# A change to a kernel

A Trainium2 kernel in raw Bass. Each change is traced through the code before it is run; then its result is given, and at the end why.

## The inputs

The reference program's inputs, by name, type and shape:

~~~text
x: float32 [8, 512, 256]
ctx_1024: float32 [8, 512, 256]
mask_BxS2_bf1: bool [8, 512]
L0_attn_W_q: float32 [256, 256]
L0_attn_W_k: float32 [256, 256]
L0_attn_W_v: float32 [256, 256]
L0_attn_W_g: float32 [256, 256]
L0_attn_W_o: float32 [256, 256]
L0_attn_log_decay: float32 [256]
L0_xattn_Wq: float32 [256, 1024]
L0_xattn_bq: float32 [1024]
L0_xattn_Wk: float32 [256, 1024]
L0_xattn_bk: float32 [1024]
L0_xattn_Wv: float32 [256, 1024]
L0_xattn_bv: float32 [1024]
L0_xattn_Wo: float32 [1024, 256]
L0_xattn_bo: float32 [256]
L0_ffn_fast_b: float32 [16, 16]
L0_ffn_w_fc: float32 [1024, 256]
L0_ffn_w_proj: float32 [256, 1024]
L0_ffn_u: float32 [1024, 16]
L0_ffn_v: float32 [16, 256]
L0_ffn_gate: float32 []
~~~

## The kernel

This version passes the check below. Parts that the changes do not touch are left out, as marked.

~~~python
from contextlib import ExitStack
import concourse.bass as bass
from concourse import mybir
ACT = mybir.ActivationFunctionType
ALU = mybir.AluOpType
AX = mybir.AxisListType
F32 = mybir.dt.float32
F32R = mybir.dt.float32r
F16 = mybir.dt.float16
BF16 = mybir.dt.bfloat16
U8 = mybir.dt.uint8
P = 128
B, T, D = 8, 512, 256
DK = D // P
NT = T // P
# ... lines 16 to 18 left out
PAIRS = HEADS // 2
HALF = PAIRS // 2
# ... lines 21 to 47 left out
def decoder_layer(nc, a, out):
    x1_dram = nc.dram_tensor("x1_scratch", [D, B * T], F32, kind="Internal").ap()
    y2_dram = nc.dram_tensor("y2_scratch", [D, B * T], F32, kind="Internal").ap()
    with ExitStack() as whole:
        def sb(ctx, name, shape, dt):
            return ctx.enter_context(nc.sbuf_tensor(name, shape, dt))
        def sem(name):
            return whole.enter_context(nc.semaphore(name))
# ... lines 56 to 66 left out
        ps = whole.enter_context(nc.psum_tensor("ps", [P, 8, T], F32))
# ... lines 68 to 70 left out
        with ExitStack() as attention:
# ... lines 72 to 78 left out
            with ExitStack() as ctx:
                ca = cross_attention_phase(block, ctx, sb, sem, a, c, ps, x1_dram, y2_dram, la, f)
        ffn_phase(block, f, ca, c, sem, y2_dram, out)
class Tail:
    pass
class FeedForward:
    RH = 4
    def __init__(self, ctx, sb, named_sem, c, ps):
        def sem(name):
            return named_sem("c_" + name)
# ... lines 89 to 91 left out
        self.y3, self.sq3 = (sb(ctx, n, [P, DK, T], F32) for n in ("y3", "sq3"))
        self.est2, self.inv2, self.rs2, self.y3_sum = (sb(ctx, n, [P, T], F32) for n in ("est2", "inv2", "rs2", "y3_sum"))
        self.tern = sb(ctx, "tern_r", [P, HK, D], F32R)
        y2_odd, x2_odd = (sb(ctx, n, [P, DK, T], F32) for n in ("y2_odd", "x2_odd"))
        self.w_hi = sb(ctx, "wfc_hi", [P, DK, HID], F32R)
        self.w_lo = sb(ctx, "wfc_lo", [P, DK, HID], F32R)
        y2_even, x2_even = (sb(ctx, n, [P, DK, T], F32) for n in ("y2_even", "x2_even"))
        self.y2, self.x2 = (y2_even, y2_odd), (x2_even, x2_odd)
        with ExitStack() as first:
            self.first_sum, self.first_rs = (sb(first, n, [P, T], F32) for n in ("first_sum", "first_rs"))
            self.first_sq = sb(first, "first_sq", [P, DK, T], F32)
        self.first_est, self.first_inv = self.first_sq[:, 0], self.first_sq[:, 1]
        self.x_hi, self.x_lo = zip(*((sb(ctx, "cx_hi" + n, [P, DK, T], F32R), sb(ctx, "cx_lo" + n, [P, DK, T], F32R))
# ... lines 105 to 115 stand in the diff
        self.sq2_out, self.sq2_sum_out, self.var2_ps, self.est2_out, self.rs2_out, self.x2_out, self.x_split = sems(
            "sq2_out", "sq2_sum_out", "var2_ps", "est2_out", "rs2_out", "x2_out", "x_split")
        self.h_ps, self.relu_out, self.hi_out, self.rr_out, self.lo_out, self.p_ps, self.y3_out = sems(
            "h_ps", "relu_out", "hi_out", "rr_out", "lo_out", "p_ps", "y3_out")
        self.HIDDEN = [ps[:, i, :] for i in (3, 6, 1, 2)]
        self.STAT2_FIRST, self.STAT2, self.STAT3 = ps[:, 3, :], ps[:, 0, :], ps[:, 5, :]
        self.OUT = (ps[:, 4, :], ps[:, 7, :])
    def stat2(self, b):
        return self.STAT2_FIRST if isinstance(b, int) and b == 0 else self.STAT2
    def squares2(self, b):
        return (self.first_sq, self.first_sum) if isinstance(b, int) and b == 0 else (self.sq2, self.sq2_sum)
    def norm2(self, b):
# ... lines 128 to 135 left out
    def weights_lo(self, dve, k):
        dve.wait_ge(self.w_round, k + 1)
        dve.tensor_tensor(self.w_lo[:, k], self.c["wfc"][:, k], f32(self.w_hi[:, k]), ALU.subtract).then_inc(
            self.w_split, 1)
    def ternary(self, pool):
        pool.tensor_copy(self.tern[:], self.c["tern"][:]).then_inc(self.tern_out, 1)
# ... lines 142 to 161 left out
    def sum_squares2(self, dve, b, first):
# ... lines 163 to 165 left out
        sq, total = self.squares2(b)
        dve.tensor_tensor(total[:], sq[:, 0], sq[:, 1], ALU.add).then_inc(self.sq2_sum_out, 1)
# ... lines 168 to 171 left out
    def inverse_root(self, dve, stat, norm, est_out, rs_out, b):
        est, inv, rs = norm
        dve.wait_ge(est_out, 3 * b + 3)
        dve.scalar_tensor_tensor(out=rs, in0=stat, scalar=self.c["eps"][:, 0:1], in1=inv, op0=ALU.add,
                                 op1=ALU.mult).then_inc(rs_out, 1)
        dve.wait_ge(rs_out, 2 * b + 1)
        dve.scalar_tensor_tensor(out=rs, in0=rs, scalar=-3.0, in1=est, op0=ALU.add,
# ... lines 179 to 192 left out
    def split2_lo(self, dve, b, par):
        dve.wait_ge(self.x_split, 2 * b + 1)
        dve.tensor_tensor(self.x_lo[par][:], self.x2[par][:], f32(self.x_hi[par][:]), ALU.subtract).then_inc(
            self.x_split, 1)
def linear_attention_phase(block, ctx, sb, named_sem, a, c, ps, x1_dram):
    def sem(name):
        return named_sem("a_" + name)
# ... lines 200 to 256 left out
    est_out, rs_out, x1_out, stored = sem("est_out"), sem("rs_out"), sem("x1_out"), sem("stored")
# ... lines 258 to 264 left out
    def _(sp):
# ... lines 266 to 287 left out
        def load_and_store(b, par):
            sp.wait_ge(y_out, 2 * b - 2)
            sp.dma_start(x[:, par], batch_cols(a["xT"], b)).then_inc(x_in[par], 16)
            if b >= 3:
                sp.wait_ge(x1_out, b - 2)
                sp.dma_start(batch_cols(x1_dram, b - 3), x1[:]).then_inc(stored, 16)
# ... lines 294 to 297 left out
        sp.wait_ge(stored, 16)
        sp.dma_start(c["raw"][:, 0], batch_cols(x1_dram, 0)).then_inc(raw_in, 16)
        sp.wait_ge(x1_out, B - 2)
        sp.dma_start(batch_cols(x1_dram, B - 3), x1[:]).then_inc(stored, 16)
        def store_x1(b):
            sp.wait_ge(x1_out, b + 1)
            sp.dma_start(batch_cols(x1_dram, b), x1[:]).then_inc(stored, 16)
        la.store_x1 = store_x1
    @block.gpsimd
    def _(pool):
        pool.wait_ge(x_in[1], 16)
        for i, w in enumerate(("wq", "wk", "wv")):
# ... lines 310 to 313 left out
            for j in range(CHUNKS):
# ... lines 315 to 317 left out
                pool.tensor_tensor(c[w + "_lo"][part], stage[part], f32(c[w + "_hi"][part]),
                                   ALU.subtract).then_inc(stage_split, 1)
        for k in range(DK):
# ... lines 321 to 323 left out
            pool.tensor_tensor(wfc[:, k], above[:, k], wfc[:, k], ALU.subtract).then_inc(f_step, 1)
# ... lines 325 to 327 left out
            pool.tensor_tensor(c["wfc"][:, k], c["wfc"][:, k], wfc[:, k], ALU.add).then_inc(f_step, 1)
        for k in range(DK):
# ... lines 330 to 332 left out
            pool.tensor_tensor(c["tern"][:, rows], c["tern"][:, rows], wpr[:, rows], ALU.subtract).then_inc(f_step, 1)
# ... lines 334 to 392 left out
    def _(dve):
# ... lines 394 to 396 left out
        def split_x(b, par):
# ... lines 398 to 402 left out
            dve.tensor_tensor(x_lo[:, par], x[:, par], f32(x_hi[:, par]), ALU.subtract).then_inc(x_split, 1)
        def split_weight(i, w, src):
            dve.tensor_copy(w_hi[w][:], src).then_inc(w_split, 1)
            dve.wait_ge(w_split, 2 * i + 1)
            dve.tensor_tensor(w_lo[w][:], src, f32(w_hi[w][:]), ALU.subtract).then_inc(w_split, 1)
# ... lines 408 to 418 left out
        for j in range(5):
            dve.tensor_scalar(nbit[:], bits[:, j, :], -1.0, 1.0, ALU.mult, ALU.add).then_inc(pow_step, 1)
            n += 1
            dve.wait_ge(pow_step, n)
            dve.scalar_tensor_tensor(out=factor[:], in0=bits[:, j, :], scalar=decay[:, j:j + 1],
                                     in1=nbit[:], op0=ALU.mult, op1=ALU.add).then_inc(pow_step, 1)
# ... lines 425 to 432 left out
        def finish_y(b, par):
            for m in range(DK):
# ... lines 435 to 437 left out
                dve.scalar_tensor_tensor(out=y[:, m], in0=x[:, par, m], scalar=2.0, in1=VY[:, m],
                                         op0=ALU.mult, op1=ALU.add).then_inc(y_out, 1)
# ... lines 440 to 442 left out
            dve.tensor_tensor(tile_sum[:], y[:, 0], y[:, 1], ALU.add).then_inc(y_sum_out, 1)
        def sum_squares(b):
            dve.wait_ge(sq_out, b + 1)
            dve.wait_ge(mean_ps, b + 1)
            dve.tensor_tensor(tile_sum[:], sq[:, 0], sq[:, 1], ALU.add).then_inc(sq_sum_out, 1)
        def subtract_mean(b):
# ... lines 449 to 453 left out
            dve.tensor_tensor(dev[:], y[:], mean, ALU.subtract).then_inc(dev_out, 1)
# ... lines 455 to 461 left out
        def root(b):
# ... lines 463 to 465 left out
            dve.scalar_tensor_tensor(out=rs[:], in0=ST, scalar=c["eps"][:, 0:1], in1=inv[:], op0=ALU.add,
                                     op1=ALU.mult).then_inc(rs_out, 1)
            dve.wait_ge(rs_out, 2 * b + 1)
            dve.scalar_tensor_tensor(out=rs[:], in0=rs[:], scalar=-3.0, in1=est[:], op0=ALU.add,
                                     op1=ALU.mult).then_inc(rs_out, 1)
        def scale_x1(b):
            dve.wait_ge(rs_out, 2 * b + 2)
            if not (isinstance(b, int) and b == 0):
                dve.wait_ge(stored, 16 * b)
# ... lines 475 to 481 left out
        def split_gated(b):
# ... lines 483 to 487 left out
            dve.tensor_tensor(og_lo[:], og[:], f32(og_hi[:]), ALU.subtract).then_inc(og_split, 1)
# ... lines 489 to 536 left out
        def sum_out_weights():
            dve.wait_ge(f_abs, 2)
            dve.tensor_reduce(psc[:], wabs[:].rearrange("p k (j n) -> p n (k j)", n=D), AX.X,
                              ALU.add).then_inc(f_sum, 1)
# ... lines 541 to 545 left out
        dve.tensor_tensor(scale[:], wabs[:, 0], wabs[:, 1], ALU.add).then_inc(f_sum, 1)
# ... lines 547 to 555 left out
    def _(pe):
# ... lines 557 to 562 left out
        def project(bank, w, r_hi, r_lo, m):
            return split_matmul(pe, bank, [(w_hi[w][:, k, m * P:(m + 1) * P], w_lo[w][:, k, m * P:(m + 1) * P],
                                            r_hi[:, k], r_lo[:, k]) for k in range(DK)])
        def queries(b, par):
            if not (isinstance(b, int) and b == 0):
                pe.wait_ge(gate_used, b)
            for m in range(DK):
                project(QO[:, m], "M", x_hi[:, par], x_lo[:, par], m).then_inc(qm_ps, 1)
        def outputs(b):
            pe.wait_ge(og_split, 2 * b + 2)
            pe.wait_ge(v_out, 2 * b + 2)
            for m in range(DK):
                project(VY[:, m], "WoT", og_hi, og_lo, m).then_inc(y_ps, 1)
        def gates(b, par):
# ... lines 577 to 579 left out
            for m in range(DK):
                mm = project(G[:, m], "WgT", x_hi[:, par], x_lo[:, par], m)
# ... lines 582 to 683 left out
    la.raw_in, la.vec_in, la.f_step, la.stored, la.stage_split = raw_in, vec_in, f_step, stored, stage_split
    la.qm_ps, la.g_out, la.s_out, la.gate_used, la.y_out, la.rs_out = qm_ps, g_out, s_out, gate_used, y_out, rs_out
    return la
def cross_attention_phase(block, ctx, sb, named_sem, a, c, ps, x1_dram, y2_dram, la, f):
    def sem(name):
        return named_sem("b_" + name)
    ca = Tail()
# ... lines 691 to 693 left out
    att_hi, att_lo = (sb(ctx, "att_" + n, [P, HALF, T], F32R) for n in ("hi", "lo"))
# ... lines 695 to 698 left out
    acc, acc_lo = sb(ctx, "acc", [P, 2, T], F32), sb(ctx, "acc_lo", [P, 2, T], F16)
    acc_hi = sb(ctx, "acc_hi", [P, 2, T], F16)
    prob = sb(ctx, "prob", [P, NT, 2, T], F32)
# ... lines 702 to 709 left out
    mcol = sb(ctx, "mcol", [P, NT], F32)
    sb(ctx, "spare_end", [P, NT, P - 4], F32)
    nmx = sb(ctx, "nmx", [P, 2, NT, 2], F32R)
    ones_r = sb(ctx, "ones_r", [P, P], F32R)
    ones_h = sb(ctx, "ones_h", [P, DH], F16)
    wo = c["wo"]
    wo_sum, wo_mean = (sb(ctx, n, [P, PAIRS], F32) for n in ("wo_sum", "wo_mean"))
    bo = sb(ctx, "bo_centred", [P, DK], F32)
    x_in, ctx_in, mask_in, mcol_in, res_in = (sem(n) for n in ("x_in", "ctx_in", "mask_in", "mcol_in", "res_in"))
    consts, mask_done, mcol_out = sem("consts"), sem("mask_done"), sem("mcol_out")
    x_rounded, x_split, c_rounded, c_split = sem("x_rounded"), sem("x_split"), sem("c_rounded"), sem("c_split")
    q_ps, q_hi_out, q_lo_out = sem("q_ps"), sem("q_hi_out"), sem("q_lo_out")
# ... lines 722 to 728 stand in the diff
    newton, norm_out, att_hi_out, att_out = sem("newton"), sem("norm_out"), sem("att_hi_out"), sem("att_out")
    v_ps, v_out, o_ps, o_out, stored = sem("v_ps"), sem("v_out"), sem("o_ps"), sem("o_out"), sem("stored")
    OWN = (slice(0, DH), slice(DH, P))
    SCORE = (ps[:, 0:2, :], ps[:, 2:4, :])
    SMAX = (ps[:, 4:6, :], ps[:, 6:8, :])
    FIRST_KEY, FIRST_QUERY = (ps[:, 2, :], ps[:, 3, :]), (ps[:, 6, :], ps[:, 0, :])
    FIRST_SMAX = (FIRST_KEY, FIRST_QUERY)
# ... lines 736 to 742 stand in the diff
    def _(sp):
        def load_masks(b):
            sp.dma_start(mask_u8[:], row_of(a["mask"], b).partition_broadcast(P)).then_inc(mask_in, 16)
            cols = a["mask_cols"][b] if isinstance(b, int) else \
                a["mask_cols"][bass.ds(b, 1)].rearrange("b p k -> (b p) k")
            sp.dma_start(mcol_u8[:], cols).then_inc(mcol_in, 16)
        def load_context(b):
            sp.wait_ge(c_split, b)
            sp.dma_start(raw_c, batch_cols(a["cT"], b)).then_inc(ctx_in, 16)
        def load_inputs(b):
            sp.wait_ge(x_split, b)
            sp.dma_start(raw_x, batch_cols(x1_dram, b)).then_inc(x_in, 16)
# ... lines 755 to 758 left out
        def store(b):
            sp.wait_ge(o_out, 4 * b + 4)
            sp.dma_start(batch_cols(y2_dram, b), y2[:]).then_inc(stored, 16)
        def load_residual(b):
            if not (isinstance(b, int) and b == 0):
                sp.wait_ge(stored, 16 * b)
            sp.dma_start(y2[:], batch_cols(x1_dram, b)).then_inc(res_in, 16)
        def load_norm(b):
            sp.wait_ge(stored, 16 * b + 16)
# ... lines 768 to 802 left out
        sp.wait_ge(la.stored, 16 * B)
# ... lines 804 to 809 left out
    def _(pool):
        def add_key_tiles(g, kt, first):
            total = acc[:]
            pool.wait_ge(exp_out, 4 * g + kt + 1)
            if kt == 1:
                if not first:
                    pool.wait_ge(sum_lo_out, g)
                pool.tensor_tensor(total, prob[:, 0], prob[:, 1], ALU.add).then_inc(acc_out, 1)
            else:
                pool.wait_ge(acc_out, 3 * g + kt - 1)
                pool.tensor_tensor(total, total, prob[:, kt], ALU.add).then_inc(acc_out, 1)
        EDGE = 16
        flat, flat_hi = (t[:].rearrange("p h t -> p (h t)") for t in (acc, acc_hi))
        def high_sums(g, first):
            pool.wait_ge(acc_out, 3 * g + 3)
            if not first:
                pool.wait_ge(den_ps, g)
            pool.tensor_tensor(flat_hi[:, :EDGE], flat[:, :EDGE], c["ones_w"][:, :EDGE], ALU.mult).then_inc(sum_hi_out, 1)
            pool.tensor_copy(flat_hi[:, EDGE:], flat[:, EDGE:]).then_inc(sum_hi_out, 1)
        def low_sums(g):
            pool.wait_ge(sum_hi_out, 2 * g + 2)
            pool.tensor_tensor(acc_lo[:], acc[:], acc_hi[:], ALU.subtract).then_inc(sum_lo_out, 1)
        def split_x(b):
            pool.wait_ge(x_rounded, b + 1)
            pool.tensor_tensor(x_lo[:], raw_x, f32(x_hi[:]), ALU.subtract).then_inc(x_split, 1)
        def split_c(b):
            pool.wait_ge(c_rounded, b + 1)
            pool.tensor_tensor(c_lo[:], raw_c, f32(c_hi[:]), ALU.subtract).then_inc(c_split, 1)
        def centre_output_weight(half):
            rows = slice(half * HALF, half * HALF + HALF)
            means = wo_mean[:, rows].rearrange("p (k o) -> p k o", o=1).to_broadcast([P, HALF, D])
            pool.wait_ge(wo_summed, 2)
            pool.tensor_tensor(wo[:, rows], wo[:, rows], means, ALU.subtract).then_inc(wo_centred, 1)
        def split_output_weight(half):
            rows = slice(half * HALF, half * HALF + HALF)
            pool.wait_ge(wo_centred, half + 1)
            pool.tensor_copy(wo_hi[:, rows], wo[:, rows]).then_inc(wo_split, 1)
            pool.wait_ge(wo_split, 2 * half + 1)
            pool.tensor_tensor(wo_lo[:, rows], wo[:, rows], f32(wo_hi[:, rows]), ALU.subtract).then_inc(wo_split, 1)
# ... lines 849 to 854 stand in the diff
                add_key_tiles(g, 2, False)
                add_key_tiles(g, 3, False)
                high_sums(g, first and p == 0)
                low_sums(g)
                if first and p == HALF:
                    centre_output_weight(1)
# ... lines 861 to 869 stand in the diff
        pool.tensor_copy(c_hi[:], raw_c).then_inc(c_rounded, 1)
        split_c(0)
        pool.tensor_copy(x_hi[:], raw_x).then_inc(x_rounded, 1)
        split_x(0)
        pool.wait_ge(la.gate_used, B)
        pool.memset(f32(shift[:]), 0.0).then_inc(consts, 1)
        centre_output_weight(0)
        pool.wait_ge(la.y_out, 2 * B)
        split_output_weight(0)
        batch(0, True, False)
        with pool.Fori(1, B - 1) as b:
# ... lines 881 to 883 left out
    def _(act):
        def exps(b, g, i, first):
# ... lines 886 to 888 left out
            if not first:
                if i == 0:
                    act.wait_ge(pv_ps, g)
                act.wait_ge(acc_out, 3 * g - 3 + max(i, 1))
            act.activation(prob[:, i].rearrange("p h t -> p (h t)"), SCORE[i % 2].rearrange("p h t -> p (h t)"),
                           ACT.Exp, scale=SCALE, bias=mcol[:, i:i + 1]).then_inc(exp_out, 1)
        def values_copied(g, par, first):
# ... lines 896 to 898 left out
            act.activation(pvc[:, par], PV, ACT.Copy).then_inc(pvc_out, 1)
        def reciprocal_estimate(g, first):
            act.wait_ge(den_ps, g + 1)
            if not first:
                act.wait_ge(newton, 2 * g)
            act.activation(recip0[:], DEN, ACT.Ln).then_inc(log_out, 1)
            act.wait_ge(log_out, g + 1)
            act.activation(recip0[:], recip0[:], ACT.Exp, scale=-1.0).then_inc(recip0_out, 1)
        def attended_hi(b, g, p, first):
            act.wait_ge(norm_out, g + 1)
            if p == HALF:
# ... lines 910 to 912 left out
            act.activation(att_hi[:, p % HALF], DEN, ACT.Identity, bias=c["bv"][:, p:p + 1]).then_inc(att_hi_out, 1)
# ... lines 914 to 916 left out
        def queries_hi(g, p, bank=QUERY):
            act.wait_ge(q_ps, g + 1)
            act.activation(q_hi[:, p % 2], bank, ACT.Identity, bias=c["bq"][:, p:p + 1]).then_inc(q_hi_out, 1)
        def values_out(b, tiles, banks=VAL):
            for i in tiles:
                kt, n = divmod(i, 2)
                act.wait_ge(v_ps, 8 * b + i + 1)
                act.activation(v[:, kt, n * T:(n + 1) * T], banks[i % 2], ACT.Copy).then_inc(v_out, 1)
        def round_x(b):
            act.wait_ge(x_in, 16 * b)
            act.wait_ge(q_ps, PAIRS * b)
# ... lines 928 to 932 left out
        def batch(b, first, last):
            for p in range(PAIRS):
# ... lines 935 to 946 left out
                if first and p == 1:
                    act.wait_ge(la.stored, 16 * B)
                if p > 0:
                    attended_hi(b, g - 1, p - 1, first)
                elif not first:
                    attended_hi(b - 1, g - 1, PAIRS - 1, False)
# ... lines 953 to 960 left out
                if last and p == HALF:
# ... lines 962 to 981 left out
        def last_reciprocal():
            reciprocal_estimate(PAIRS * B - 1, False)
        def last_attended():
            attended_hi(B - 1, PAIRS * B - 1, PAIRS - 1, False)
        ca.last_reciprocal_estimate, ca.last_attended_hi = last_reciprocal, last_attended
    @block.vector
    def _(dve):
        tiles_scored = dve.alloc_register("tiles_scored")
        def prepare_mask(b, first):
# ... lines 991 to 993 left out
            dve.tensor_scalar(mask[:], mask_u8[:], 1.0, -MASKED, ALU.subtract, ALU.mult).then_inc(mask_done, 1)
        def prepare_mask_columns(b, first):
            dve.wait_ge(mcol_in, 16 * b + 16)
            if not first:
                dve.wait_ge(exp_out, 4 * PAIRS * b)
            dve.tensor_scalar(mcol[:], mcol_u8[:], 1.0, -MASKED, ALU.subtract, ALU.mult).then_inc(mcol_out, 1)
        def negated_maxima(b, g, p):
            if p == 0:
                dve.wait_ge(mask_done, b + 1)
            for t in range(NT):
# ... lines 1004 to 1008 left out
                for h in range(2):
                    dve.tensor_tensor_reduce(junk[:, t % 2, h], SMAX[t % 2][:, h], mask[:], -1.0, -LOWEST, ALU.add,
                                             ALU.min, nmx[:, p % 2, t, h:h + 1]).then_inc(nm_out, 1)
        def first_maxima(t):
            dve.wait_ge(smax_ps, t + 1)
            for h in range(2):
                dve.tensor_tensor_reduce(junk[:, t % 2, h], FIRST_SMAX[t % 2][h], mask[:], -1.0, -LOWEST, ALU.add,
                                         ALU.min, nmx[:, 0, t, h:h + 1]).then_inc(nm_out, 1)
        def reciprocal(g):
            dve.wait_ge(recip0_out, g + 1)
            dve.tensor_tensor(DEN, DEN, recip0[:], ALU.mult).then_inc(newton, 1)
            dve.wait_ge(newton, 2 * g + 1)
            dve.scalar_tensor_tensor(out=DEN, in0=DEN, scalar=2.0, in1=recip0[:], op0=ALU.subtract,
                                     op1=ALU.mult).then_inc(newton, 1)
        def normalise(g, p):
            dve.wait_ge(newton, 2 * g + 2)
            dve.wait_ge(pvc_out, g + 1)
            dve.scalar_tensor_tensor(out=DEN, in0=pvc[:, p % 2], scalar=-1.0, in1=DEN, op0=ALU.mult,
                                     op1=ALU.mult).then_inc(norm_out, 1)
        def attended_lo(g, p):
            dve.wait_ge(att_hi_out, g + 1)
            dve.scalar_tensor_tensor(out=att_lo[:, p % HALF], in0=DEN, scalar=c["bv"][:, p:p + 1],
                                     in1=f32(att_hi[:, p % HALF]), op0=ALU.add, op1=ALU.subtract).then_inc(att_out, 1)
        def keys_lo(g, p, bank=KEY):
            dve.wait_ge(k_hi_out, g + 1)
            dve.scalar_tensor_tensor(out=k_lo[:, p % 2], in0=bank, scalar=c["bk"][:, p:p + 1],
                                     in1=f32(k_hi[:, p % 2]), op0=ALU.add, op1=ALU.subtract).then_inc(k_lo_out, 1)
        def queries_lo(g, p, bank=QUERY):
            dve.wait_ge(q_hi_out, g + 1)
            dve.scalar_tensor_tensor(out=q_lo[:, p % 2], in0=bank, scalar=c["bq"][:, p:p + 1],
                                     in1=f32(q_hi[:, p % 2]), op0=ALU.add, op1=ALU.subtract).then_inc(q_lo_out, 1)
        def projected_out(b, half, tiles=range(DK), banks=OUT):
            for m in tiles:
                if m == 0 and half == 0:
                    dve.wait_ge(res_in, 16 * b + 16)
                if m == 0 and half == 1:
                    dve.wait_ge(o_out, 2 * DK * b + DK)
                dve.wait_ge(o_ps, DK * (2 * b + half) + m + 1)
                if half == 0:
                    dve.scalar_tensor_tensor(out=y2[:, m], in0=banks[m], scalar=bo[:, m:m + 1],
# ... lines 1049 to 1054 stand in the diff
                nxt = not (last and p == PAIRS - 1)
                nxt2 = not (last and p >= PAIRS - 2)
                p2 = (p + 2) % PAIRS
                pn, bn = (p + 1, b) if p < PAIRS - 1 else (0, b + 1)
                if nxt:
                    negated_maxima(bn, g + 1, pn)
                if p == PAIRS - 2 and not last:
                    prepare_mask(b + 1, False)
                if p == PAIRS - 1 and not last:
# ... lines 1064 to 1073 stand in the diff
                if last and p == 0:
                    f.weights_lo(dve, 0)
                    f.weights_lo(dve, 1)
                    f.sum_squares2(dve, 0, True)
                if p == 0 and not first:
                    projected_out(b - 1, 1)
                if last and p == HALF:
                    f.root2(dve, 0)
                    projected_out(b, 0, (0,))
                    f.scale2(dve, 0, 0)
                    projected_out(b, 0, (1,))
                    f.split2_hi(dve, 0, 0)
                elif p == HALF:
# ... lines 1087 to 1098 left out
        dve.tensor_tensor(bo[:], c["bo"][:], ps[:, 1, 0:1].to_broadcast([P, DK]), ALU.subtract).then_inc(bo_centred, 1)
# ... lines 1100 to 1105 left out
        dve.tensor_reduce(wo_sum[:], wo[:], AX.X, ALU.add).then_inc(wo_summed, 1)
# ... lines 1107 to 1118 left out
        def last_reciprocal():
            reciprocal(PAIRS * B - 1)
            normalise(PAIRS * B - 1, PAIRS - 1)
        ca.last_reciprocal = last_reciprocal
        ca.last_attended_lo = lambda: attended_lo(PAIRS * B - 1, PAIRS - 1)
        ca.last_projected = lambda m: projected_out(B - 1, 1, (m,), LAST_OUT)
    @block.tensor
    def _(pe):
# ... lines 1127 to 1134 left out
        def queries(b, g, p, bank=QUERY):
            if p == 0:
                pe.wait_ge(x_split, b + 1)
            heads(bank, "wq", x_hi, x_lo, p).then_inc(q_ps, 1)
        def key_scores(g, p, kt):
            par, cols, banks = p % 2, slice(kt * P, (kt + 1) * P), SCORE[kt % 2]
            if kt == 0:
# ... lines 1142 to 1146 left out
            if kt == 0:
# ... lines 1148 to 1156 left out
        def max_scores(g, p, t):
            par, toks = p % 2, slice(t * P, (t + 1) * P)
            for h in range(2):
                mm = pe.matmul(SMAX[t % 2][:, h], q_hi[OWN[h], par, toks], k_hi[OWN[h], par], start=True, stop=True)
            mm.then_inc(smax_ps, 1)
        def weighted_values(g, p, tiles):
            for kt in tiles:
                if kt == 0:
                    pe.wait_ge(exp_out, 4 * g + 3)
                for h in range(2):
                    cols = slice((2 * p + h) * DH, (2 * p + h + 1) * DH)
                    mm = pe.matmul(PV[OWN[h], :], v[:, kt, cols], prob[:, kt, h, :],
# ... lines 1169 to 1177 stand in the diff
        def values(b, tiles, banks=VAL):
            for i in tiles:
                kt, n = divmod(i, 2)
                if i >= 2:
                    pe.wait_ge(v_out, 8 * b + i - 1)
                split_matmul(pe, banks[i % 2], [
                    (c_hi[:, k, kt * P:(kt + 1) * P], c_lo[:, k, kt * P:(kt + 1) * P],
                     c["wv_hi"][:, k, n * T:(n + 1) * T], c["wv_lo"][:, k, n * T:(n + 1) * T])
                    for k in range(DK)]).then_inc(v_ps, 1)
        def project(b, half, first, banks=OUT):
            if first:
                pe.wait_ge(wo_split, 2 * half + 2)
            pe.wait_ge(att_out, PAIRS * b + HALF * half + HALF - 1)
            for m in range(DK):
                cols = slice(m * P, (m + 1) * P)
                for i in range(HALF):
                    p = HALF * half + i
                    if m == 0 and i == HALF - 1:
                        pe.wait_ge(att_out, PAIRS * b + p + 1)
                    pe.matmul(banks[m], wo_hi[:, p, cols], att_hi[:, i], start=(i == 0), stop=False)
                    pe.matmul(banks[m], wo_lo[:, p, cols], att_hi[:, i], start=False, stop=False)
                    mm = pe.matmul(banks[m], wo_hi[:, p, cols], att_lo[:, i], start=False, stop=(i == HALF - 1))
                mm.then_inc(o_ps, 1)
        def batch(b, first, last):
            for p in range(PAIRS):
# ... lines 1203 to 1207 left out
                if not head:
                    pe.wait_ge(pvc_out, g)
                key_scores(g, p, 0)
                if nxt:
# ... lines 1212 to 1214 left out
                    if p == 1 and not first:
                        pe.wait_ge(o_out, 2 * DK * b - 1)
                    if p == HALF + 1:
                        pe.wait_ge(o_out, 2 * DK * b + 1)
# ... lines 1219 to 1223 left out
                if last and p == HALF + 1:
                    pe.wait_ge(f.rs2_out, 1)
                key_scores(g, p, 1)
                if nxt:
                    pe.wait_ge(q_lo_out, g + 2)
                    if p == 1 and not first:
                        pe.wait_ge(o_out, 2 * DK * b)
                    if p == HALF + 1:
                        pe.wait_ge(o_out, 2 * DK * b + DK)
                    max_scores(g + 1, pn, 1)
                pe.wait_ge(exp_out, 4 * g + 1)
# ... lines 1235 to 1238 left out
                pe.wait_ge(exp_out, 4 * g + 2)
# ... lines 1240 to 1244 left out
                if not head:
                    if nxt:
                        pe.wait_ge(nm_out, 8 * g + 14)
                    sums(g - 1)
                weighted_values(g, p, (1, 2))
                pe.wait_ge(exp_out, 4 * g + 4)
# ... lines 1251 to 1257 left out
                if p == 0 and not first:
                    project(b - 1, 1, True)
                if last and p == HALF:
                    f.var2_first(pe)
                if p == HALF:
                    project(b, 0, first)
# ... lines 1264 to 1290 left out
        first_max_scores(2)
        values(0, (5,), FIRST_VAL)
        pe.wait_ge(nm_out, 4)
        first_max_scores(3)
        values(0, (6,), FIRST_VAL)
        values(0, (7,), FIRST_VAL)
        pe.wait_ge(la.rs_out, 2 * B - 1)
        pe.wait_ge(consts, 3)
        batch(0, True, False)
        with pe.Fori(1, B - 1) as b:
            batch(b, False, False)
# ... lines 1302 to 1311 stand in the diff
        return named_sem("c_" + name)
    mean3_ps, dev3_out, sq3_out, var3_ps = sem("mean3_ps"), sem("dev3_out"), sem("sq3_out"), sem("var3_ps")
    est3_out, rs3_out, x3_out = sem("est3_out"), sem("rs3_out"), sem("x3_out")
    y3_sum_out, sq3_sum_out = sem("y3_sum_out"), sem("sq3_sum_out")
    pscale, RH, HIDDEN, OUT, STAT2, STAT3 = c["pscale"], f.RH, f.HIDDEN, f.OUT, f.STAT2, f.STAT3
    r, rr, h_hi, h_lo = f.r, f.rr, f.h_hi, f.h_lo
    y3, dev3, sq3, x3, y3_sum, sq3_sum = f.y3, f.dev3, f.sq3, f.x3, f.y3_sum, f.sq3_sum
    HALVES = (slice(0, T // 2), slice(T // 2, T))
    LAST_STAT = tuple(bank[:, cols] for bank, cols in zip((STAT2, STAT3), HALVES))
    LAST_OUT = tuple([bank[:, cols] for bank in banks] for banks, cols in zip((OUT, HIDDEN[:2]), HALVES))
    @block.sync
    def _(sp):
        def load(b):
            sp.wait_ge(f.x2_out, b - 1)
            sp.wait_ge(ca.stored, 16 * b + 16)
            sp.dma_start(f.y2[b % 2][:], batch_cols(y2_dram, b)).then_inc(f.y_in[b % 2], 16)
        def store(b):
            sp.wait_ge(x3_out, b + 1)
            sp.dma_start(batch_cols(out, b), x3[:]).then_inc(f.stored, 16)
# ... lines 1331 to 1336 left out
        for j, cols in enumerate(HALVES):
            sp.wait_ge(x3_out, B + j)
            sp.dma_start(batch_cols(out, B - 1)[:, :, cols], x3[:, :, cols]).then_inc(f.stored, 16)
        sp.wait_ge(f.stored, 16 * (B + 1))
    @block.scalar
    def _(act):
        def norm3_root(b, first):
            f.norm_root(act, STAT3, (f.est3[:], f.inv3[:]), var3_ps, est3_out, rs3_out, b, first)
        def hidden(b, i, first):
            n = HK * b + i
            act.wait_ge(f.h_ps, n + 1)
            act.activation(r[:, i % RH, :], HIDDEN[i % RH], ACT.Relu).then_inc(f.relu_out, 1)
            act.wait_ge(f.relu_out, n + 1)
# ... lines 1350 to 1372 stand in the diff
            if last:
                norm3_root(b - 1, second)
            hidden(b, 7, first)
            if not (first or last):
                norm3_root(b - 1, second)
        batch(0, 0, True, False, False)
        batch(1, 1, False, True, False)
        with act.Fori(2, B - 3, 2) as i:
            batch(i, 0, False, False, False)
            batch(i + 1, 1, False, False, False)
        batch(B - 2, 0, False, False, False)
        batch(B - 1, 1, False, False, True)
        def last_squares(j, cols):
            act.wait_ge(dev3_out, B + j)
            act.activation(sq3[:, :, cols], dev3[:, :, cols], ACT.Square).then_inc(sq3_out, 1)
# ... lines 1388 to 1402 left out
    def _(dve):
        def sum_y3(b, first):
# ... lines 1405 to 1407 left out
            dve.tensor_tensor(y3_sum[:], y3[:, 0], y3[:, 1], ALU.add).then_inc(y3_sum_out, 1)
        def sum_squares3(b, first):
            dve.wait_ge(dev3_out, b + 1)
            dve.tensor_tensor(sq3[:], dev3[:], dev3[:], ALU.mult).then_inc(sq3_out, 1)
# ... lines 1412 to 1414 left out
            dve.tensor_tensor(sq3_sum[:], sq3[:, 0], sq3[:, 1], ALU.add).then_inc(sq3_sum_out, 1)
        def hidden_lo(b, i):
# ... lines 1417 to 1419 left out
            dve.tensor_tensor(h_lo[:, i, :], rr[:, i % RH, :], f32(h_hi[:, i, :]), ALU.subtract).then_inc(f.lo_out, 1)
        def residual(b, par, first):
            for m in range(DK):
# ... lines 1423 to 1425 left out
                dve.scalar_tensor_tensor(out=y3[:, m], in0=OUT[m], scalar=pscale[:, m:m + 1],
                                         in1=f.x2[par][:, m], op0=ALU.mult, op1=ALU.add).then_inc(f.y3_out, 1)
        def deviate3(b, first):
# ... lines 1429 to 1431 left out
            dve.tensor_tensor(dev3[:], y3[:], STAT3.rearrange("p (o t) -> p o t", o=1).to_broadcast([P, DK, T]),
                              ALU.subtract).then_inc(dev3_out, 1)
        def root3(b):
            f.inverse_root(dve, STAT3, (f.est3[:], f.inv3[:], f.rs3[:]), est3_out, rs3_out, b)
        def scale3(b, first):
            if not first:
                dve.wait_ge(f.stored, 16 * b)
            dve.scalar_tensor_tensor(out=x3[:], in0=dev3[:], scalar=-0.5, in1=f.both(f.rs3[:]), op0=ALU.mult,
                                     op1=ALU.mult).then_inc(x3_out, 1)
        def batch(b, par, first, second, last):
            if not first:
                residual(b - 1, 1 - par, second)
                sum_y3(b - 1, second)
            hidden_lo(b, 0)
# ... lines 1446 to 1463 stand in the diff
                    ca.last_projected(0)
                f.scale2(dve, b + 1, 1 - par)
            hidden_lo(b, 6)
            if first:
                ca.last_projected(1)
            if not last:
                f.split2_hi(dve, b + 1, 1 - par)
            if last:
                root3(b - 1)
            hidden_lo(b, 7)
            if not last:
# ... lines 1475 to 1486 left out
        def last_residual(j, cols):
            for m in range(DK):
# ... lines 1489 to 1491 left out
                dve.scalar_tensor_tensor(out=y3[:, m, cols], in0=LAST_OUT[j][m], scalar=pscale[:, m:m + 1],
                                         in1=f.x2[1][:, m, cols], op0=ALU.mult, op1=ALU.add).then_inc(f.y3_out, 1)
# ... lines 1494 to 1496 left out
            dve.tensor_tensor(y3_sum[:, cols], y3[:, 0, cols], y3[:, 1, cols], ALU.add).then_inc(y3_sum_out, 1)
        def last_deviation(j, cols):
# ... lines 1499 to 1502 left out
            dve.tensor_tensor(dev3[:, :, cols], y3[:, :, cols], mean, ALU.subtract).then_inc(dev3_out, 1)
        def last_sum_squares(j, cols):
# ... lines 1505 to 1507 left out
            dve.tensor_tensor(sq3_sum[:, cols], sq3[:, 0, cols], sq3[:, 1, cols], ALU.add).then_inc(sq3_sum_out, 1)
        def last_normalise(j, cols):
            f.inverse_root(dve, LAST_STAT[j], (f.est3[:, cols], f.inv3[:, cols], f.rs3[:, cols]), est3_out, rs3_out,
                           B - 1 + j)
            if j == 0:
                dve.wait_ge(f.stored, 16 * (B - 1))
            rs = f.rs3[:, cols].rearrange("p (o t) -> p o t", o=1).to_broadcast([P, DK, T // 2])
            dve.scalar_tensor_tensor(out=x3[:, :, cols], in0=dev3[:, :, cols], scalar=-0.5, in1=rs, op0=ALU.mult,
# ... lines 1516 to 1526 left out
    def _(pe):
        def var2(b):
            pe.wait_ge(f.sq2_sum_out, b + 1)
            pe.wait_ge(f.rs2_out, 2 * b)
            pe.matmul(STAT2, c["mean_w"][:], f.sq2_sum[:], start=True, stop=True).then_inc(f.var2_ps, 1)
# ... lines 1532 to 1539 left out
        def hidden(b, par, i, first):
            if i == 0:
                pe.wait_ge(f.x_split, 2 * b + 2)
            if not (first and i < RH):
                pe.wait_ge(f.relu_out, HK * b + i - RH + 1)
            cols = slice(i * P, (i + 1) * P)
            split_matmul(pe, HIDDEN[i % RH], [(f.w_hi[:, k, cols], f.w_lo[:, k, cols], f.x_hi[par][:, k],
                                               f.x_lo[par][:, k]) for k in range(DK)]).then_inc(f.h_ps, 1)
        def project(b, m, tiles):
            for k in tiles:
                pe.wait_ge(f.lo_out, HK * b + k + 1)
                w = f.tern[:, k, m * P:(m + 1) * P]
                pe.matmul(OUT[m], w, h_hi[:, k, :], start=(k == 0), stop=False)
                mm = pe.matmul(OUT[m], w, h_lo[:, k, :], start=False, stop=(k == HK - 1))
            if tiles[-1] == HK - 1:
                mm.then_inc(f.p_ps, 1)
        def project_half(j, m, tiles):
            for k in tiles:
                pe.wait_ge(f.lo_out, HK * (B - 1) + k + 1)
                w = f.tern[:, k, m * P:(m + 1) * P]
                pe.matmul(LAST_OUT[j][m], w, h_hi[:, k, HALVES[j]], start=(k == 0), stop=False)
                mm = pe.matmul(LAST_OUT[j][m], w, h_lo[:, k, HALVES[j]], start=False, stop=(k == HK - 1))
# ... lines 1562 to 1579 stand in the diff
            if first:
                pe.wait_ge(f.tern_out, 1)
            else:
# ... lines 1583 to 1593 stand in the diff
                    project_half(0, m, range(0, 6))
                project_half(1, 0, range(0, 6))
                for m in range(DK):
                    project_half(0, m, (6, 7))
                project_half(1, 1, range(0, 6))
                for m in range(DK):
                    project_half(1, m, (6, 7))
            else:
                for m in range(DK):
                    project(b, m, range(0, 6))
                var3(b - 1)
            if not last:
                for m in range(DK):
                    project(b, m, (6, 7))
            if first:
                pe.wait_ge(ca.o_out, 2 * DK * B)
# ... lines 1610 to 1660 left out
~~~

## The check

Each version is built for the chip and then run in the instruction-level simulator with its race detector on. The run must end, and the outputs must be finite and agree with the reference within bounds. A version can fail by a data race, a semaphore race, a deadlock, NaN or inf, wrong values, a read of memory that it has not written, or a refusal by the build. The simulator fills memory that was never written with NaN and refuses most reads of bytes that still belong to an earlier tile.

## Change 1, to the kernel above

~~~diff
--- before.py
+++ after.py
@@ -105,11 +105,12 @@
                                      for n in ("_even", "_odd")))
         self.sq2 = sb(ctx, "sq2", [P, DK, T], F32)
         self.sq2_sum, self.sq3_sum = (sb(ctx, n, [P, T], F32) for n in ("sq2_sum", "sq3_sum"))
-        self.dev3, self.x3 = (sb(ctx, n, [P, DK, T], F32) for n in ("dev3", "x3"))
+        sb(ctx, "attended_hi", [P, HALF * T], F32)
         self.est3, self.inv3, self.rs3 = (sb(ctx, n + "3", [P, T], F32) for n in ("est", "inv", "rs"))
         sb(ctx, "attention_tail", [P, 18 * T], F32)
+        self.rr = sb(ctx, "relu2", [P, self.RH, T], F32)
+        self.dev3, self.x3 = (sb(ctx, n, [P, DK, T], F32) for n in ("dev3", "x3"))
         self.r = sb(ctx, "relu", [P, self.RH, T], F32)
-        self.rr = sb(ctx, "relu2", [P, self.RH, T], F32)
         self.h_hi, self.h_lo = (sb(ctx, "h_" + n, [P, HK, T], F32R) for n in ("hi", "lo"))
         self.y_in = sems("y_in_even", "y_in_odd")
         self.stored, self.w_round, self.w_split, self.tern_out = sems("stored", "w_round", "w_split", "tern_out")
@@ -722,7 +723,7 @@
     k_ps, k_hi_out, k_lo_out = sem("k_ps"), sem("k_hi_out"), sem("k_lo_out")
     smax_ps, nm_out, row_in = sem("smax_ps"), sem("nm_out"), [sem("row_in_even"), sem("row_in_odd")]
     st_ps, exp_out, pv_ps, pvc_out, acc_out = sem("st_ps"), sem("exp_out"), sem("pv_ps"), sem("pvc_out"), sem("acc_out")
-    sum_hi_out, sum_lo_out = sem("sum_hi_out"), sem("sum_lo_out")
+    sum_hi_out, sum_lo_out, last_sum_out = sem("sum_hi_out"), sem("sum_lo_out"), sem("last_sum_out")
     den_ps, log_out, recip0_out = sem("den_ps"), sem("log_out"), sem("recip0_out")
     wo_split = sem("wo_split")
     wo_summed, wo_centred, bo_ps, bo_centred = sem("wo_summed"), sem("wo_centred"), sem("bo_ps"), sem("bo_centred")
@@ -736,7 +737,7 @@
     PV, KEY, QUERY, DEN = ps[:, 0, :], ps[:, 2, :], ps[:, 6, :], ps[:, 5, :]
     FIRST_VAL, VAL = (ps[:, 4, :], ps[:, 5, :]), (ps[:, 4, :], ps[:, 7, :])
     OUT = (ps[:, 4, :], ps[:, 7, :])
-    LAST_OUT = f.HIDDEN[:2]
+    LAST_OUT = (f.HIDDEN[0], DEN)
     def per_pair(b, p):
         return b * PAIRS + p
     @block.sync
@@ -849,6 +850,10 @@
         def batch(b, first, last):
             for p in range(PAIRS):
                 g = per_pair(b, p)
+                if last and p == PAIRS - 1:
+                    pool.wait_ge(q_ps, PAIRS * B)
+                    f.ternary(pool)
+                    break
                 add_key_tiles(g, 1, first and p == 0)
                 if p == PAIRS - 2 and not last:
                     split_x(b + 1)
@@ -861,9 +866,6 @@
                     split_output_weight(1)
                 if p == PAIRS - 3 and not last:
                     split_c(b + 1)
-                if last and p == PAIRS - 1:
-                    pool.wait_ge(q_ps, PAIRS * B)
-                    f.ternary(pool)
         pool.memset(f32(ones_r[:]), 1.0).then_inc(consts, 1)
         pool.memset(ones_h[:], 1.0).then_inc(consts, 1)
         pool.wait_ge(la.raw_in, 32)
@@ -1049,6 +1051,21 @@
                                              in1=y2[:, m], op0=ALU.add, op1=ALU.add).then_inc(o_out, 1)
                 else:
                     dve.tensor_tensor(y2[:, m], banks[m], y2[:, m], ALU.add).then_inc(o_out, 1)
+        total = f.y3
+        def last_key_sums(g):
+            dve.wait_ge(exp_out, 4 * g + 2)
+            dve.tensor_tensor(total[:], prob[:, 0], prob[:, 1], ALU.add).then_inc(last_sum_out, 1)
+            for kt in (2, 3):
+                dve.wait_ge(exp_out, 4 * g + kt + 1)
+                dve.wait_ge(last_sum_out, kt - 1)
+                dve.tensor_tensor(total[:], total[:], prob[:, kt], ALU.add).then_inc(last_sum_out, 1)
+        def last_high_sums(g):
+            dve.wait_ge(last_sum_out, 3)
+            dve.wait_ge(den_ps, g)
+            dve.tensor_copy(acc_hi[:], total[:]).then_inc(last_sum_out, 1)
+        def last_low_sums():
+            dve.wait_ge(last_sum_out, 4)
+            dve.tensor_tensor(acc_lo[:], total[:], acc_hi[:], ALU.subtract).then_inc(last_sum_out, 1)
         def batch(b, first, last):
             for p in range(PAIRS):
                 g = per_pair(b, p)
@@ -1064,10 +1081,15 @@
                     prepare_mask_columns(b + 1, False)
                 if last and p == PAIRS - 1:
                     f.split2_lo(dve, 0, 0)
+                    last_key_sums(g)
                 if not (first and p == 0):
                     reciprocal(g - 1)
                     normalise(g - 1, (p - 1) % PAIRS)
+                    if last and p == PAIRS - 1:
+                        last_high_sums(g)
                     attended_lo(g - 1, (p - 1) % PAIRS)
+                if last and p == PAIRS - 1:
+                    last_low_sums()
                 if nxt2:
                     keys_lo(g + 2, p2)
                     queries_lo(g + 2, p2)
@@ -1169,9 +1191,12 @@
                                    start=(kt == 0), stop=(kt == NT - 1))
             if tiles[-1] == NT - 1:
                 mm.then_inc(pv_ps, 1)
-        def sums(g):
+        def sums(g, last=False):
             for n, part in enumerate((acc_hi, acc_lo)):
-                pe.wait_ge((sum_hi_out, sum_lo_out)[n], (2 * g + 2, g + 1)[n])
+                if last:
+                    pe.wait_ge(last_sum_out, 4 + n)
+                else:
+                    pe.wait_ge((sum_hi_out, sum_lo_out)[n], (2 * g + 2, g + 1)[n])
                 for h in range(2):
                     mm = pe.matmul(DEN[OWN[h], :], ones_h[:], part[:, h, :], start=(n == 0), stop=(n == 1))
             mm.then_inc(den_ps, 1)
@@ -1302,10 +1327,10 @@
         batch(B - 1, False, True)
         def last_sums():
             pe.wait_ge(att_out, PAIRS * B - 1)
-            sums(PAIRS * B - 1)
+            sums(PAIRS * B - 1, True)
         ca.last_sums = last_sums
         ca.last_project = lambda: project(B - 1, 1, False, LAST_OUT)
-    ca.acc_out, ca.pvc_out, ca.o_out, ca.stored, ca.exp_out = acc_out, pvc_out, o_out, stored, exp_out
+    ca.last_sum_out, ca.pvc_out, ca.o_out, ca.stored, ca.exp_out = acc_out, pvc_out, o_out, stored, exp_out
     return ca
 def ffn_phase(block, f, ca, c, named_sem, y2_dram, out):
     def sem(name):
@@ -1350,23 +1375,24 @@
             if i == 0 and not first:
                 act.wait_ge(f.p_ps, 2 * b)
             act.activation(h_hi[:, i, :], r[:, i % RH, :], ACT.Square).then_inc(f.hi_out, 1)
+            if first and i == 0:
+                act.wait_ge(ca.last_sum_out, 3)
             if not (first and i < RH):
                 act.wait_ge(f.lo_out, n - RH + 1)
             act.activation(rr[:, i % RH, :], r[:, i % RH, :], ACT.Square).then_inc(f.rr_out, 1)
         def batch(b, par, first, second, last):
-            if first:
-                act.wait_ge(ca.acc_out, 3 * PAIRS * B)
             hidden(b, 0, first)
             hidden(b, 1, first)
+            if first:
+                ca.last_reciprocal_estimate()
             if not last:
                 f.norm2_square(act, b + 1, 1 - par)
-            for i in (2, 3, 4):
-                hidden(b, i, first)
-            if first:
-                ca.last_reciprocal_estimate()
-            hidden(b, 5, first)
+            hidden(b, 2, first)
+            hidden(b, 3, first)
             if first:
                 ca.last_attended_hi()
+            hidden(b, 4, first)
+            hidden(b, 5, first)
             if not last:
                 f.norm2_root(act, b + 1, False)
             hidden(b, 6, first)
@@ -1446,18 +1472,18 @@
             hidden_lo(b, 1)
             if not last:
                 f.sum_squares2(dve, b + 1, False)
+            if first:
+                ca.last_reciprocal()
             hidden_lo(b, 2)
             if not first:
                 deviate3(b - 1, second)
             hidden_lo(b, 3)
+            if first:
+                ca.last_attended_lo()
             if not first:
                 sum_squares3(b - 1, second)
             hidden_lo(b, 4)
-            if first:
-                ca.last_reciprocal()
             hidden_lo(b, 5)
-            if first:
-                ca.last_attended_lo()
             if not last:
                 f.root2(dve, b + 1)
                 if first:
@@ -1562,18 +1588,21 @@
             if tiles[-1] == HK - 1:
                 mm.then_inc(f.p_ps, 1)
         def batch(b, par, first, second, last):
-            for i in (0, 1, 2, 3):
+            for i in (0, 1, 2):
                 hidden(b, par, i, first)
+            if first:
+                ca.last_sums()
+            hidden(b, par, 3, first)
             if not first:
                 mean3(b - 1, second)
             hidden(b, par, 4, first)
-            if first:
-                ca.last_sums()
-                pe.wait_ge(ca.pvc_out, PAIRS * B)
-            if not last:
+            if not (first or last):
                 var2(b + 1)
             hidden(b, par, 5, first)
             hidden(b, par, 6, first)
+            if first:
+                pe.wait_ge(ca.pvc_out, PAIRS * B)
+                var2(b + 1)
             if last:
                 var3(b - 1)
             hidden(b, par, 7, first)
@@ -1583,11 +1612,11 @@
                 pe.wait_ge(f.y3_out, 2 * b)
             if first:
                 for m in range(DK):
-                    project(b, m, range(0, 4))
-                pe.wait_ge(f.relu_out, 6)
+                    project(b, m, range(0, 2))
+                pe.wait_ge(f.relu_out, 5)
                 ca.last_project()
                 for m in range(DK):
-                    project(b, m, range(4, 6))
+                    project(b, m, range(2, 6))
             elif last:
                 pe.wait_ge(f.relu_out, HK * b + 6)
                 for m in range(DK):
~~~

### Trace

1. Hunks in order.
- `FeedForward.__init__`: a placeholder `attended_hi` of HALF*T takes the old place of `dev3`/`x3`. `rr` follows `attention_tail`, then `dev3`/`x3`, then `r`, then `h_hi`/`h_lo`.
- Semaphores: new `last_sum_out`.
- `LAST_OUT`: banks (3, 6) become (3, 5), since DEN is bank 5.
- Pool `batch`: in the last pair of the last batch it only waits `q_ps`, runs `ternary` and breaks.
- DVE: `last_key_sums`, `last_high_sums`, `last_low_sums` on `total = f.y3`, placed around `reciprocal`/`normalise`/`attended_lo` of pair g-1.
- PE `sums(g, last)`: waits `last_sum_out` 4 and 5. `ca.acc_out` is replaced by `ca.last_sum_out`.
- FFN ACT: the `ca.acc_out` wait replaced by a wait for `ca.last_sum_out` 3, which is still the semaphore `acc_out`, before the first `rr` write; the last estimate and `attended_hi` move earlier.
- FFN DVE: `last_reciprocal` and `last_attended_lo` move earlier.
- FFN PE: `last_sums` after hidden 2, `var2` after hidden 6, `last_project` after projects 0..1 and `relu_out` 5.

2. Layout in units of 2 KiB per partition, from the base of `f`, with HK = 8, HID = 1024, PAIRS = 8, HALF = 4 (inferred from `values`, `DH` slices and `range(0, 6)`, `(6, 7)`). y3 0-2, sq3 2-4, est2/inv2/rs2/y3_sum 4-8, tern 8-12, odd pair 12-16, w_hi/w_lo 16-24, even pair 24-28, x_hi/x_lo 28-36, sq2 36-38, sums 38-40. Old: dev3/x3 40-44, est3.. 44-47, tail 47-65, r 65-69, rr 69-73, h 73-89. New: placeholder 40-44, est3.. 44-47, tail 47-65, rr 65-69, dev3/x3 69-73, r 73-77, h 77-93. Growth is 4 units, 8 KiB. The base and the attention tiles are partly left out, so no total can be formed.

3. Does the new `r` or `h_hi`, now written without an `acc_out` wait, land on live attention data? If att_hi is at 40 and att_lo at 44, then 13 hidden units, acc 2, acc_lo 1, acc_hi 1 end exactly at 65, and `prob` (8 units) is 65-73. The sizes of wo_hi/wo_lo (8), y2 (2), pvc (2), recip0 (1) add up to those 13. This fits the name `attention_tail`, though it remains inference. Then only `rr`, `dev3` and `x3` cover `prob`. Tiles after `prob` would include v, keys and queries, read by PE before its first hidden matmul. ACT writes `r` after `h_ps` 1, and by the Trainium skill's TensorE page matmuls start and complete in program order. The exact addresses of `ones_h` and `nmx` are left out.

4. `rr[:, 0]` over `prob`: readers in the last pair are DVE (`last_key_sums`) and PE (`weighted_values`). ACT's `attended_hi(g-1)` in the last pair waits `norm_out` g, which DVE raises in `normalise(g-1)`, after the reads of `prob` in `last_key_sums(g)`; the PE read is before `h_ps` 1. Pool reads of the previous pair are covered because the last exps wait `acc_out` up to 3g, and Pool gives 3 per pair. Closed.

5. `last_sum_out` count: 0+1 gives 1, kt=2 waits 1 and makes 2, kt=3 waits 2 and makes 3, high waits 3 and makes 4, low waits 4 and makes 5. PE waits `4 + n`: 4 for acc_hi, 5 for acc_lo. A single engine increments in a chain with waits, so no wait can be met by a different increment. Same-engine read-after-write on `total` and `acc_hi` is covered by those waits, as the Trainium skill's VectorE page demands.

6. `acc_hi` overwrite: `sums(g - 1)` reads it, and its `den_ps` increment brings the count to g. `last_high_sums` waits `den_ps, g`. Pool's read of `acc_hi` in `low_sums(g-1)` precedes `sum_lo_out`, for which PE waited. `acc_lo` is written later on the same engine. Shapes are [P,2,T] on all sides; F32 to F16 on DVE in SBUF is legal.

7. `total = f.y3`, units 0-2: does anything live there in the last pair? The first write waits `exp_out` 4g+2 for g = 63. By then PE has done every key, query and value projection: with `nxt2` false from pair PAIRS-2, no projection is left. If the region held projection weights it is dead. `tern` at 8-12 in the same low area is filled under a `q_ps` wait only, which points to such weights. What overlays it is left out. `f.y3` is read only after DVE wrote it, so no unwritten read. The readers of `total` are DVE; its later user `residual(0)`, DVE in batch 1, waits `p_ps` 1, which PE raises after `last_sums` waited `last_sum_out` 5.

8. Pool: `ternary` now runs without having seen the last pair's exps. It has seen those of pair PAIRS-2 and `q_ps` PAIRS*B. The removed additions have no other visible consumer: exps wait `acc_out` at most 3g, `sums` for the last pair no longer waits `sum_lo_out`, and `ca.acc_out` is gone from the printed FFN lines.

9. Deadlock question in the last pair: DVE waits `exp_out` 4g+4 before `reciprocal(g-1)`; ACT's `attended_hi(g-1)` waits `norm_out` g, which follows that. If ACT issued exp 3 after `attended_hi`, they would wait for ever. The order of exps stands in the omitted ACT lines 935 to 946 and 953 to 960. PE waits `exp_out` 4g+2, then runs `sums(g - 1)`, then `weighted_values(g, p, (1, 2))`, then waits 4g+4. None of these PE waits needs `norm_out` g: `sums(g-1)` needs DEN freed by pair g-2 only. The den estimate can thus not precede exp 2's scores, and exps before `attended_hi` is the natural arrangement. Not proven by a printed line.

10. FFN batch 0, all queues. PE: h0-h2; `last_sums` waits `att_out` 63 and `last_sum_out` 5, both from DVE's attention code, so available. ACT: h0, h1, estimate (`den_ps` 64), squares. DVE: lo 0, lo 1, `sum_squares2(1)`, `last_reciprocal`, lo 2, lo 3, `last_attended_lo`. ACT gives h2, h3, `attended_hi` before h4, so DVE's wait is met. h4 waits `lo_out` 1. PE h6 waits `relu_out` 3, then `pvc_out` 64, then `var2(1)` waits `sq2_sum_out` 2. ACT `norm2_root(1)` comes after h5, whose `h_ps` 6 is before `var2`. DVE `root2` is after lo 5. `last_project` needs `lo_out` 2 and `relu_out` 5, both ahead of `root2`. PE h7 needs `relu_out` 4. No cycle.

11. Banks. `var2` writes bank 0 = PV, after `pvc_out` 64. `last_sums` writes bank 5 after `att_out` 63, so pair 62's DEN readers are done. `last_project` m=0 writes bank 3 after `relu_out` 5, the reader of hidden 4. m=1 writes bank 5 only after `att_out` 64, reached inside m=0; ACT's read of DEN precedes via `att_hi_out`. The next users of banks 3 and 5 come in batch 1, after `pe.wait_ge(ca.o_out, 2 * DK * B)`. Hidden 0 on bank 3 follows the `exp_out` 4g+4 wait. No same-bank overlap, which the Trainium skill's PSUM page makes an error.

12. Accumulation groups: bank 3 and bank 5 each carry a single group opened with start at i = 0; projects 0..1 remain open in banks 4 and 7, untouched. Closed.

13. Weighing. The semaphore counts, bank reuse and FFN ordering close on printed lines. Open points rest on omitted lines: ACT's exp order (deadlock if adverse), what `y3` overlays, and 8 KiB of growth. The riskiest new access is the `rr` write over `prob`, closed by ACT's wait for `norm_out` g in `attended_hi(g-1)`. The sizes fit a deliberate layout, so a pass is the forecast.

Verdict before the run: it passes the check (chance of passing: 77 in 100).

### Result

The version passed the check. It also gave the right result on a Trainium2 chip.

## Why change 1 passed

A near version failed with a semaphore race:

~~~text
SemaphoreRace: DVE (I-4079) increments semaphore 198:b_acc_out from 189 to 190 and is not ordered after Pool (I-2277)'s wait for it >= 188, which can be met by Pool (I-2274) (incremented it to 188) and also by this update: on hardware the wait may pass after either.
~~~

From that version to this one (the hunks that bear on the fault; 2 others are left out):

~~~diff
--- before.py
+++ after.py
@@ -724,5 +724,5 @@
     smax_ps, nm_out, row_in = sem("smax_ps"), sem("nm_out"), [sem("row_in_even"), sem("row_in_odd")]
     st_ps, exp_out, pv_ps, pvc_out, acc_out = sem("st_ps"), sem("exp_out"), sem("pv_ps"), sem("pvc_out"), sem("acc_out")
-    sum_hi_out, sum_lo_out = sem("sum_hi_out"), sem("sum_lo_out")
+    sum_hi_out, sum_lo_out, last_sum_out = sem("sum_hi_out"), sem("sum_lo_out"), sem("last_sum_out")
     den_ps, log_out, recip0_out = sem("den_ps"), sem("log_out"), sem("recip0_out")
     wo_split = sem("wo_split")
@@ -1055,16 +1055,16 @@
         def last_key_sums(g):
             dve.wait_ge(exp_out, 4 * g + 2)
-            dve.tensor_tensor(total[:], prob[:, 0], prob[:, 1], ALU.add).then_inc(acc_out, 1)
+            dve.tensor_tensor(total[:], prob[:, 0], prob[:, 1], ALU.add).then_inc(last_sum_out, 1)
             for kt in (2, 3):
                 dve.wait_ge(exp_out, 4 * g + kt + 1)
-                dve.wait_ge(acc_out, 3 * g + kt - 1)
-                dve.tensor_tensor(total[:], total[:], prob[:, kt], ALU.add).then_inc(acc_out, 1)
+                dve.wait_ge(last_sum_out, kt - 1)
+                dve.tensor_tensor(total[:], total[:], prob[:, kt], ALU.add).then_inc(last_sum_out, 1)
         def last_high_sums(g):
-            dve.wait_ge(acc_out, 3 * g + 3)
+            dve.wait_ge(last_sum_out, 3)
             dve.wait_ge(den_ps, g)
-            dve.tensor_copy(acc_hi[:], total[:]).then_inc(sum_hi_out, 2)
-        def last_low_sums(g):
-            dve.wait_ge(sum_hi_out, 2 * g + 2)
-            dve.tensor_tensor(acc_lo[:], total[:], acc_hi[:], ALU.subtract).then_inc(sum_lo_out, 1)
+            dve.tensor_copy(acc_hi[:], total[:]).then_inc(last_sum_out, 1)
+        def last_low_sums():
+            dve.wait_ge(last_sum_out, 4)
+            dve.tensor_tensor(acc_lo[:], total[:], acc_hi[:], ALU.subtract).then_inc(last_sum_out, 1)
         def batch(b, first, last):
             for p in range(PAIRS):
@@ -1192,7 +1192,10 @@
             if tiles[-1] == NT - 1:
                 mm.then_inc(pv_ps, 1)
-        def sums(g):
+        def sums(g, last=False):
             for n, part in enumerate((acc_hi, acc_lo)):
-                pe.wait_ge((sum_hi_out, sum_lo_out)[n], (2 * g + 2, g + 1)[n])
+                if last:
+                    pe.wait_ge(last_sum_out, 4 + n)
+                else:
+                    pe.wait_ge((sum_hi_out, sum_lo_out)[n], (2 * g + 2, g + 1)[n])
                 for h in range(2):
                     mm = pe.matmul(DEN[OWN[h], :], ones_h[:], part[:, h, :], start=(n == 0), stop=(n == 1))
@@ -1374,5 +1377,5 @@
             act.activation(h_hi[:, i, :], r[:, i % RH, :], ACT.Square).then_inc(f.hi_out, 1)
             if first and i == 0:
-                act.wait_ge(ca.acc_out, 3 * PAIRS * B)
+                act.wait_ge(ca.last_sum_out, 3)
             if not (first and i < RH):
                 act.wait_ge(f.lo_out, n - RH + 1)
~~~

The easiest place to break is the handover of the last pair's key sums from Pool to DVE. Pool's own chain still counts on `acc_out` when DVE starts.

For g = 62, Pool brings `acc_out` to 187, 188 and 189. Its third add waits for 3·62 + 3 − 1 = 188. DVE's first add for g = 63 waits only for `exp_out` 254. The exps behind that count passed `act.wait_ge(acc_out, 3 * g - 3 + max(i, 1))`, which is 187 for i = 0 and 1. So DVE may add while Pool is still between 187 and 188.

In the near version that add did `.then_inc(acc_out, 1)`. The message names it: DVE's increment from 189 to 190 is not ordered after Pool's wait for 188, so that wait could be met without Pool's second add.

Here the same add does `.then_inc(last_sum_out, 1)`. Only DVE increments that semaphore, reaching 3 for the sums, 4 for `acc_hi` and 5 for `acc_lo`. Each step waits for the one before, and the readers wait for exactly 3, 4 and 5. `acc_out` again has Pool as its only source.

The rule that a wait must not be met by one increment and also, in its place, by an unordered one comes from the message; the counts come from the code.

The trace in hindsight. The forecast was right. Step 5 decided it: the counts 1 to 5 come from DVE alone, in a chain. Step 8 adds that the waits left on `acc_out` need at most 3g = 189, which Pool supplies. The trace did not work out why sharing `acc_out` would fail.

Step 3 inferred the attention layout, step 7 guessed what lies under `f.y3`, and step 9 guessed the place of the exps in ACT's omitted lines. The pass settles, for the simulator, the doubts on deadlock, the `y3` overlay and the 8 KiB of growth; the right result on the chip is a separate confirmation for that run.

To carry over. When part of a counted chain moves to another engine, compare the mover's earliest increment with every wait still pending on the old semaphore. If the count that releases the mover is lower than such a wait, as 187 is below 188 here, and the mover's increment could meet that wait in place of a counted one, the moved part needs its own semaphore or an added ordering.
